# A change to a kernel

A Trainium2 kernel in Tile. Each change is traced through the code before it is run; then its result is given, and at the end why.

## The inputs

The reference program's inputs, by name, type and shape:

~~~text
x: float32 [6250, 256]
src: int32 [200000]
dst: int32 [200000]
edge_attr_3: float32 [200000, 3]
L0_gnn_W: float32 [256, 256]
L0_gnn_a_src: float32 [8, 32]
L0_gnn_a_dst: float32 [8, 32]
L0_gnn_edge_W: float32 [256, 3]
L0_gnn_edge_b: float32 [256]
L0_gnn_bias: float32 [256]
L0_mix_Wq: float32 [256, 256]
L0_mix_bq: float32 [256]
L0_mix_Wk: float32 [256, 256]
L0_mix_bk: float32 [256]
L0_mix_Wv: float32 [256, 256]
L0_mix_bv: float32 [256]
L0_mix_Wo: float32 [256, 256]
L0_mix_bo: float32 [256]
L0_mix_W1: float32 [256, 1024]
L0_mix_b1: float32 [1024]
L0_mix_W2: float32 [1024, 256]
L0_mix_b2: float32 [256]
L0_mix_ln1_g: float32 [256]
L0_mix_ln1_b: float32 [256]
L0_mix_ln2_g: float32 [256]
L0_mix_ln2_b: float32 [256]
L0_ffn_W1: float32 [256, 1024]
L0_ffn_b1: float32 [1024]
L0_ffn_Wg: float32 [1024, 8]
L0_ffn_bg: float32 [8]
L0_ffn_Wd: float32 [8, 1024, 256]
L0_ffn_bd: float32 [8, 256]
~~~

## The kernel

This version passes the check below. Parts that the changes do not touch are left out, as marked.

~~~python
import numpy as np
import concourse.bass as bass
import concourse.tile as tile
from concourse import mybir
from concourse.bass import ds
F32 = mybir.dt.float32
FR = mybir.dt.float32r
F16 = mybir.dt.float16
BF = mybir.dt.bfloat16
I32 = mybir.dt.int32
AF = mybir.ActivationFunctionType
ALU = mybir.AluOpType
AX = mybir.AxisListType
ET = mybir.EngineType
N = 6250
D = 256
# ... lines 17 to 19 left out
NG = 98
NGP = 104
NCP = NGP * 16
ROWC = 13
NSUB = 2 * NG
# ... lines 25 to 28 left out
WG = tuple(int(np.ceil(11.1 * (g + 1) / NG)) + 2 for g in range(NG))
WMAX = max(WG)
WIN = 113
AOFF = WIN - 1
ADUM = 6400
AROWS = ADUM + 256
COMB = ((74, 98), (50, 74), (23, 50), (10, 23), (0, 10))
NB = len(COMB)
PAIRS = tuple(((0,) if p == 24 else (47 - 2 * p, 48 - 2 * p)) for p in range(25))
# ... lines 38 to 44 stand in the diff
XROW = 1282
HID = 1024
NEXP = 8
def rows_of(v):
    return np.ascontiguousarray(np.repeat(v.reshape((4, 4) + v.shape[1:]).swapaxes(0, 1).reshape(v.shape), 8, axis=0))
def host_consts():
# ... lines 51 to 61 left out
    c["side"] = np.concatenate([cp[None, :] < k, cp[None, :] > k], 1).astype(np.float32)
# ... lines 63 to 78 left out
    for k, v in c.items():
        off[k] = (n, n + v.shape[1])
        n += v.shape[1]
        cols.append(v)
    return off, np.ascontiguousarray(np.concatenate(cols, 1).astype(np.float32))
COFF, CONSTS = host_consts()
def host_layout(i):
# ... lines 86 to 104 left out
    for t in range(ROWC):
# ... lines 106 to 112 left out
        rec.append(r.reshape(128, 448))
# ... lines 114 to 125 left out
    cg = [g0 for g0, _ in COMB if g0 > 0]
    a["bound"] = np.array([[first[16 * k] for k in cg] + [last[16 * k + 7] for k in cg] + [first[16 * k] for k in MBG[:-1]]], it)
    fj, lj = first[::8], slast
    ent = np.zeros((64, NB, 4), it)
# ... lines 130 to 136 left out
    a["ent"] = ent.reshape(64, NB * 4)
    a["entR"] = np.ascontiguousarray(ent[:, :, 0].T.reshape(1, NB * 64))
# ... lines 139 to 164 left out
    a["fbg"] = g("L0_ffn_bg").reshape(1, 8)
    a["fWd"] = np.ascontiguousarray(g("L0_ffn_Wd").reshape(8, 8, 128, D).transpose(0, 2, 1, 3).reshape(NEXP * 128, 8 * D))
    a["fbd"] = g("L0_ffn_bd")
    a["tokid"] = np.arange(NP, dtype=np.float32).reshape(NT, 128).T.copy()
    a["srcR"] = np.ascontiguousarray(srcp.reshape(NCP, 128))
    a["dstE"] = np.ascontiguousarray(ch)
# ... lines 171 to 183 stand in the diff
    def step(self, j):
        while True:
            if j["want"] is None:
                r = next(j["job"], None)
                if r is None:
                    j["dead"] = True
                    return False
                j["want"] = r
# ... lines 192 to 209 stand in the diff
                self.new.append(j["held"].pop(i))
            elif k == "take":
                i = next(i for i, h in enumerate(self.new) if h[0] == r[1])
                j.setdefault("held", []).append(self.new.pop(i))
            elif k == "ev":
                ks = r[1] if isinstance(r[1], list) else [r[1]]
                if any(e not in self.events for e in ks):
                    return False
                at = max(self.events[e] for e in ks)
                j["top"], j["base"] = max(j["top"], at), max(j["base"], at)
            elif k == "set":
                self.events[r[1]] = j["top"] + (r[2] if len(r) > 2 else 0)
                self.moved = True
            elif k == "spawn":
                self.spawn(r[1], r[2], j["top"])
# ... lines 225 to 228 left out
    def run(self):
        while self.jobs:
# ... lines 231 to 237 left out
            best = None
            for j in self.jobs:
# ... lines 240 to 242 left out
                ready = j["base"] if len(r) > 2 and r[2] == "i" else j["top"]
                cost = self.switch if len(r) > 3 and r[3] != self.table else 0
                key = (max(ready, self.free.get(r[0], 0)) + 3 * cost, j["rank"])
                if best is None or key < best[0]:
                    best = (key, j, ready, cost)
            if best is None:
                assert not self.jobs, ("stuck", [(j["rank"], j["want"]) for j in self.jobs])
                return
            (start, _), j, ready, cost = best
# ... lines 252 to 257 left out
            if self.log is not None:
                self.log.append((r[0], start, end, j["rank"], j["job"].__name__))
            self.used[r[0]] = self.used.get(r[0], 0) + r[1]
            j["base"] = ready
            j["top"] = max(j["top"], end + self.LAT[r[0]])
# ... lines 263 to 265 left out
class K:
    def __init__(self, ctx, nc, tc, A, out):
        self.ctx, self.nc, self.tc, self.A, self.out = ctx, nc, tc, A, out
        ec = ctx.enter_context
        self.cst = ec(tc.tile_pool(name="cst", bufs=1))
        self.ps = ec(tc.tile_pool(name="ps", bufs=1, space=bass.MemoryType.PSUM))
        self.dr = ec(tc.tile_pool(name="dr", bufs=1, space=bass.MemoryType.DRAM))
        self.plan = Plan(dict(zh=2, aT=2, nu=1, sm=1, d=2, tl=3))
    def c(self, name):
# ... lines 275 to 280 stand in the diff
        self.nc.scalar.activation(hi, src, AF.Copy)
        yield "V", 70 + 1.05 * n
        self.nc.vector.tensor_tensor(lo, src, hi.bitcast(F32) if hi.dtype == FR else hi, op=ALU.subtract)
    def rstd(self, wk, out, var, n, name):
        nc = self.nc
# ... lines 286 to 300 left out
    def first(self, wk):
        nc, A, cst, dr = self.nc, self.A, self.cst, self.dr
        V, S = nc.vector, nc.scalar
        S.preload_act_table_set("natural_log_exp_and_others")
        self.cs = cst.tile([128, CONSTS.shape[1]], F32, name="cs")
        self.ones = cst.tile([128, 128], F32, name="ones")
        V.memset(self.ones, 1.0)
        self.rs = cst.tile([128, NT], F32, name="rs")
        self.nmr = cst.tile([128, NT], F32, name="nmr")
        self.tab = dr.tile([TPAD, TROW], F32, name="tab")
        self.xt = dr.tile([NT, 128, 512], F32, name="xt")
        self.acc = dr.tile([AROWS, 264], F32, name="acc")
        self.fp = dr.tile([NSUB, 264], F32, name="fp")
        self.at = dr.tile([NGP, 36, 512], F32, name="at")
        self.grec = dr.tile([128, NGP, 56], I32, name="grec")
        self.reld = dr.tile([NCP * 128], F16, name="reld")
        self.mrow = dr.tile([NCP, 386], BF, name="mrow")
        self.mrefd = dr.tile([128, NG + 1, 2], F32, name="mrefd")
        self.base = dr.tile([NP, D], F32, name="base")
        self.iow = cst.tile([128, WMAX, 2], F16, name="iow")
        self.rel2 = cst.tile([128, NSUB], F32, name="rel2")
        self.mref = cst.tile([128, NG + 1, 2], F32, name="mref")
        self.flag = cst.tile([1, 1], I32, name="flag")
        self.est = cst.tile([128, 4, D], FR, name="estk")
        self.ad = cst.tile([128, 2], F32, name="ad")
# ... lines 326 to 332 stand in the diff
        V, S, PE = nc.vector, nc.scalar, nc.tensor
        W = wk.tile([128, 2, D], F32, name="Wn", bufs=1)
        WT = wk.tile([128, 2, D], F32, name="WTn", bufs=1)
        acol = wk.tile([128, 2, 2], F32, name="acol", bufs=1)
        yield "D", 600
# ... lines 338 to 345 left out
        V.scalar_tensor_tensor(sq, Wf, 1.0, Wf, op0=ALU.mult, op1=ALU.mult, accum_out=ss[:, 0:1])
# ... lines 347 to 350 left out
        yield ("get", "sm")
        yield "T", 200
        p = self.bank("sm")
        PE.matmul(p[:, 0:2], self.ones, ss, start=True, stop=True)
        t = wk.tile([128, 4], F32, name="p2t", bufs=1)
        b = wk.tile([128, 1], I32, name="p2b", bufs=1)
# ... lines 357 to 362 left out
        yield ("put", "sm")
# ... lines 364 to 370 left out
        V.tensor_single_scalar(b, t[:, 3:4].bitcast(I32), 0x7F800000, op=ALU.bitwise_and)
# ... lines 372 to 374 left out
        for m in range(2):
            yield ("get", "sm")
            pw = self.bank("sm")
# ... lines 378 to 383 left out
            yield ("put", "sm")
        self.weh = wk.tile([128, 2, 264], FR, name="weh", bufs=1)
        self.wel = wk.tile([128, 2, 264], FR, name="wel", bufs=1)
        yield from self.split(we, self.weh, self.wel, 528)
        yield ("set", "we")
    def p_stats(self, wk):
        nc, V = self.nc, self.nc.vector
# ... lines 391 to 398 left out
    def p_batch(self, wk, b, x):
        V = self.nc.vector
        yield ("ev", ("x", b))
        st = wk.tile([128, 7, 2], F32, name="st", bufs=3)
        bs = wk.tile([128, 7, 6], F32, name="bs", bufs=3)
# ... lines 404 to 409 left out
        sl = slice(7 * b, 7 * b + 7)
# ... lines 411 to 414 left out
            yield ("spawn", self.p_tile(wk, 7 * b + k, x[:, k, :]), 7 * b + k)
    def p_tile(self, wk, t, x):
        nc = self.nc
        V, S, PE = nc.vector, nc.scalar, nc.tensor
# ... lines 419 to 421 left out
        S.activation(xn, x, AF.Identity, bias=self.nmr[:, t:t + 1], scale=self.rs[:, t:t + 1])
# ... lines 423 to 452 left out
        V, S = nc.vector, nc.scalar
# ... lines 454 to 464 left out
        V.tensor_tensor(est, est, esa, op=ALU.add)
# ... lines 466 to 473 left out
    def p_index(self, wk):
        nc, A = self.nc, self.A
        V, S, P = nc.vector, nc.scalar, nc.gpsimd
# ... lines 477 to 498 left out
        V.tensor_tensor(self.rel2, sbr, cfs, op=ALU.subtract)
        V.tensor_tensor(self.rel2, self.rel2, pms, op=ALU.subtract)
        on2 = self.ones[0:96, 0:1].to_broadcast([96, 256])
        V.tensor_scalar(self.on2, on2, 1.0, None, op0=ALU.mult)
# ... lines 503 to 528 left out
    def p_block(self, wk, t):
        nc, A = self.nc, self.A
        V, S, P = nc.vector, nc.scalar, nc.gpsimd
# ... lines 532 to 549 left out
        V.tensor_tensor(rq, di, dc(3), op=ALU.subtract)
# ... lines 551 to 560 left out
        V.tensor_tensor(eq, eq, self.c("side").rearrange("p (n c) -> p n c", n=2)[:, :, None, :].to_broadcast([128, 2, 8, 16]), op=ALU.mult)
# ... lines 562 to 578 left out
        ne = wk.tile([128, 128], F32, name="n_jk", bufs=1)
# ... lines 580 to 607 left out
    def prologue(self, mx):
        self.dc = mx.tile([128, 6 * ROWC], I32, name="dc", bufs=1)
        self.bad = self.cst.tile([128, 20], F32, name="bad")
        with self.tc.tile_pool(name="su", bufs=2, side="right") as wk:
            self.first(wk)
            self.nc.scalar.dma_start(self.dc, self.A["dcols"])
            pl = self.plan
            pl.spawn(self.p_weights(wk), -1)
            pl.spawn(self.p_stats(wk), -2)
            pl.spawn(self.p_encoder(wk), 101)
            pl.spawn(self.p_index(wk), 102)
            pl.spawn(self.p_blocks(mx, (12, 11)), 100)
            pl.run()
    def edge_pools(self, wk):
        self.wk = wk
        self.ld, self.gt, self.st, self.oh, self.gi = {}, {}, {}, {}, {}
        self.npair = 0
        self.at4 = [self.wk.tile([128, 512], FR, name=f"at4{k}", bufs=1) for k in range(2)]
        z = self.wk.tile([128, 264], F32, name="z", bufs=1)
        self.nc.vector.memset(z, 0.0)
        self.nc.scalar.dma_start(self.acc.rearrange("(p a) f -> p a f", p=128), z[:, None, :].to_broadcast([128, AROWS // 128, 264]))
        for t in self.at4:
            self.nc.vector.tensor_scalar(t, z[:, 0:1].to_broadcast([128, 512]), self.c("one2"), None, op0=ALU.add)
    def e_loads(self):
        nc, wk = self.nc, self.wk
        t3 = self.tab.bitcast(F16).rearrange("n (s f) -> s n f", s=2)[:, :, 0:256]
        for i in range(NG):
# ... lines 635 to 649 left out
            for q in range(4):
                yield "D", 950
                v = nc.values_load(gi[0:1, 48 + q:49 + q], engines=[ET.SP], min_val=0, max_val=N,
                                   skip_runtime_bounds_check_because="destinations and the padding lie in 0..N")
# ... lines 654 to 668 left out
        nc, wk = self.nc, self.wk
# ... lines 670 to 702 left out
    def e_pair(self, i, q, j, n):
        nc, wk = self.nc, self.wk
        V, S, PE = nc.vector, nc.scalar, nc.tensor
        at4, rb, mk, hw, _ = self.ld[i]
# ... lines 707 to 715 left out
        at = self.st[i]
# ... lines 717 to 737 left out
    def e_softmax(self, i, prs):
        nc, wk = self.nc, self.wk
        g = NG - 1 - i
        V, S, PE = nc.vector, nc.scalar, nc.tensor
# ... lines 742 to 744 left out
        W = WG[g]
# ... lines 746 to 759 left out
        at = self.st.pop(i)
# ... lines 761 to 767 left out
        aT = wk.tile([128, 128], F32, name="a3")
        yield "V", 202
        V.scalar_tensor_tensor(aT, a1, 0.2, a1, op0=ALU.mult, op1=ALU.max)
        th = wk.tile([128, 2], F32, name="th")
        jk = wk.tile([128, 256], F32, name="jk", bufs=1)
# ... lines 773 to 795 left out
        V.tensor_tensor(d, aT, m, op=ALU.subtract)
# ... lines 797 to 800 left out
        S.activation(ex, d, AF.Exp, scale=self.invs)
        yield ("get", "sm")
        xp = self.bank("sm")
# ... lines 804 to 814 left out
        sl = wk.tile([128, 16, W, 8], F16, name="sl", bufs=1)
# ... lines 816 to 823 left out
    def e_aggregate(self, i, s, msk, eh, el, sh, sl):
        nc, wk = self.nc, self.wk
        V, S, PE = nc.vector, nc.scalar, nc.tensor
# ... lines 827 to 830 left out
        W = WG[g]
# ... lines 832 to 849 left out
        for h in range(2):
            yield ("get", "nu")
            nu = self.ps.tile([128, 8, W, 4], F32, name="nu", bufs=1)
# ... lines 853 to 883 left out
        v = nc.values_load(self.ld[i][4][0:1, 52 + s:53 + s], engines=[ET.Activation], min_val=0, max_val=N,
                           skip_runtime_bounds_check_because="destinations and the padding lie in 0..N")
# ... lines 886 to 888 left out
    def edges(self):
        pl = self.plan
# ... lines 891 to 894 left out
    def c_batch(self, wk, b):
        nc, A = self.nc, self.A
        V, S, PE, P = nc.vector, nc.scalar, nc.tensor, nc.gpsimd
# ... lines 898 to 939 left out
        P.indirect_dma_start(out=FR_[:nb], out_offset=None, in_=self.acc, in_offset=bass.IndirectOffsetOnAxis(ap=ix[:nb, 0:1], axis=0))
# ... lines 941 to 970 left out
        for k, R in enumerate((TR, FR_)):
            yield "V", 450
            V.tensor_tensor(R[:nb, 0:256].rearrange("p (h e) -> p h e", h=8), R[:nb, 0:256].rearrange("p (h e) -> p h e", h=8), rt[:nb, k, :, None].to_broadcast([nb, 8, 32]), op=ALU.mult)
            V.tensor_tensor(R[:nb, 256:264], R[:nb, 256:264], rt[:nb, k, :], op=ALU.mult)
        yield "V", 350
        V.tensor_tensor(TR[:nb], TR[:nb], FR_[:nb], op=ALU.add)
        yield ("get", "d")
# ... lines 978 to 984 left out
        yield "P", 1040
        P.indirect_dma_start(out=self.acc, out_offset=bass.IndirectOffsetOnAxis(ap=ix[:nb, 1:2], axis=0), in_=ro[:nb], in_offset=None)
        yield ("set", ("cb", b), 2500)
    def m_weight(self, wk, src, hi, lo, n):
        stg = wk.tile([128, 2048], F32, name="big", bufs=1)
        yield "D", 600
        self.nc.sync.dma_start(stg[:, 0:n], src)
        yield ("set", ("mw", id(hi)), 3000)
        yield ("ev", ("mw", id(hi)))
        st = stg[:, 0:n]
        yield "S", 90 + 0.9 * n
        self.nc.scalar.activation(hi, st, AF.Copy)
        yield "V", 70 + 1.05 * n
        self.nc.vector.tensor_tensor(lo, st, hi.bitcast(F32), op=ALU.subtract)
    def m_prep(self, wk):
        nc, A, V, S, PE, P = self.nc, self.A, self.nc.vector, self.nc.scalar, self.nc.tensor, self.nc.gpsimd
        yield ("ev", "blocks")
        self.wb = wk.tile([128, 2, 2048], FR, name="m_wb", bufs=1)
        self.wkv = [self.wb[:, s, 0:1024].rearrange("p (j f) -> p j f", j=2) for s in range(2)]
        for k, n in enumerate(("Wk", "Wv")):
            w = [self.wkv[s][:, :, 256 * k:256 * k + 256] for s in range(2)]
            yield from self.m_weight(wk, A[n], w[0], w[1], 512)
        br = wk.tile([128, 2048], F32, name="big", bufs=1)[0:96, 0:512]
        self.brow = wk.tile([96, 512], FR, name="m_brow", bufs=1)
# ... lines 1009 to 1012 left out
        yield "V", 300
        V.tensor_tensor(br[64:96, 0:256], br[64:96, 0:256], br[64:96, 256:512], op=ALU.add)
        yield "S", 500
        S.activation(self.brow, br, AF.Copy)
        yield "V", 1700
# ... lines 1018 to 1024 stand in the diff
        V.memset(self.kvacc, 0.0)
        for k in range(2):
            V.memset(self.vt[k], 1.0)
        yield ("spawn", self.x_weights(wk), 1070)
        for t in range(NT):
            if t >= 2:
                yield ("ev", ("a", t - 2))
            yield ("spawn", self.m_a(wk, t), 1000 + t)
        yield ("ev", [("a", NT - 1), ("a", NT - 2), "wd"])
# ... lines 1034 to 1039 left out
        wqo = wk.tile([128, 2, 2, 2, 256], FR, name="m_wqo", bufs=1)
# ... lines 1041 to 1044 left out
        yield from self.m_weight(wk, A["Wq"], f(wq[:, 0]), f(wq[:, 1]), 512)
        yield from self.m_weight(wk, A["Wo"], f(wo[:, 0]), f(wo[:, 1]), 512)
# ... lines 1047 to 1050 left out
        stg = wk.tile([128, 2048], F32, name="big", bufs=1)
        yield "D", 3000
        nc.sync.dma_start(stg, A["W1"])
# ... lines 1054 to 1062 left out
        for j in range(2):
            sj = stg[:, 1024 * j:1024 * j + 1024]
# ... lines 1065 to 1068 left out
        yield ("get", "d")
        d = self.bank("d")
        yield "T", 3500
        for m in range(8):
            for j in range(2):
                PE.matmul(d[:, m:m + 1], stg[:, 1024 * j + 128 * m:1024 * j + 128 * m + 128], lnc[:, 2 + j:3 + j], start=(j == 0), stop=(j == 1))
# ... lines 1075 to 1078 left out
        yield ("spawn", self.m_loads(wk), 1099)
        for p in range(25):
            if p >= 1:
                yield ("ev", ("b1", p - 1))
            yield ("spawn", self.m_b(wk, p), 1100 + p)
        yield ("ev", [("b", p) for p in range(25)])
        yield ("set", "mixed")
    def m_a(self, wk, t):
        nc = self.nc
        V, S, PE = nc.vector, nc.scalar, nc.tensor
# ... lines 1089 to 1106 left out
        S.activation(r, r, AF.Exp, scale=-1.0)
# ... lines 1108 to 1125 left out
    def norm(self, wk, y, sm, nt, name):
        V, S = self.nc.vector, self.nc.scalar
        jk = self.jk
# ... lines 1129 to 1139 left out
        S.activation(a(2), a(2), AF.Exp, scale=-0.5)
        yield "V", 80
        V.tensor_tensor(a(3), a(2), a(2), op=ALU.mult)
# ... lines 1143 to 1145 left out
        V.scalar_tensor_tensor(a(4), a(3), 1.5, a(2), op0=ALU.add, op1=ALU.mult)
        yield "V", 80
        V.tensor_tensor(a(5), a(4), a(0), op=ALU.mult)
# ... lines 1149 to 1164 left out
    def m_b(self, wk, p):
        nc = self.nc
        V, S, PE, P = nc.vector, nc.scalar, nc.tensor, nc.gpsimd
        nt, t0 = len(PAIRS[p]), PAIRS[p][0]
# ... lines 1169 to 1193 left out
        sm = wk.tile([128, 2], F32, name="m_sm", bufs=4)
        for t in range(nt):
# ... lines 1196 to 1206 left out
            at = wk.tile([128, 256], F32, name="m_at", bufs=1)
# ... lines 1208 to 1215 left out
            aT = wk.tile([128, 2, 2, 128], FR, name="m_aT", bufs=1)
# ... lines 1217 to 1243 left out
        xT = wk.tile([128, 2, 2, 256], FR, name="m_xT", bufs=1)
# ... lines 1245 to 1249 left out
        x1 = wk.tile([128, 2, 256], F32, name="m_x1", bufs=1)
# ... lines 1251 to 1269 left out
        sm = wk.tile([128, 2], F32, name="m_sm", bufs=4)
# ... lines 1271 to 1294 left out
    def pow2(self, wk, s, sq, name):
        nc, V, S = self.nc, self.nc.vector, self.nc.scalar
# ... lines 1297 to 1303 left out
        S.activation(t, t, AF.Exp, scale=0.5)
        yield "V", 300
        V.tensor_single_scalar(b, t.bitcast(I32), 0x7F800000, op=ALU.bitwise_and)
# ... lines 1307 to 1309 left out
    def x_weights(self, wk):
        nc, A = self.nc, self.A
        V, S, PE = nc.vector, nc.scalar, nc.tensor
# ... lines 1313 to 1316 left out
        for e in range(9):
            stg = wk.tile([128, 2048], F32, name="m_w2", bufs=1)
            jk = wk.tile([128, 2048], F32, name="m_wqo", bufs=1)
            yield "D", 600, "i"
            nc.sync.dma_start(stg, A["fWd"][128 * e:128 * e + 128] if e < 8 else A["fW1"])
            yield ("set", ("xw", e), 4000)
            yield ("ev", ("xw", e))
            for j in range(2):
                yield "S", 1050, "i"
                S.activation(jk[:, 0:1024], stg[:, 1024 * j:1024 * j + 1024], AF.Square, accum_out=sq[:, 2 * e + j:2 * e + j + 1], scale=1.0 if e < 8 else 32.0)
        yield "V", 100
        V.scalar_tensor_tensor(b[:, 8:16], b[:, 0:8], 2.0, b[:, 0:8], op0=ALU.mult, op1=ALU.mult, accum_out=sq[:, 18:19])
        yield ("get", "d")
# ... lines 1330 to 1337 left out
        wi = yield from self.pow2(wk, self.sw, t[:, 0:1], "x_pw")
        hi = yield from self.pow2(wk, self.sh, t[:, 1:2], "x_ph")
        yield "V", 80
        V.tensor_tensor(self.yi, wi, hi, op=ALU.mult)
        for e in range(8):
            stg = wk.tile([128, 2048], F32, name="m_w2", bufs=1)
            h = wk.tile([128, 2, 2048], F16, name="m_wqo", bufs=1)
            yield "D", 600, "i"
            nc.sync.dma_start(stg, A["fWd"][128 * e:128 * e + 128])
            yield ("set", ("xv", e), 4000)
            yield ("ev", ("xv", e))
            for j in range(2):
                sl = slice(1024 * j, 1024 * j + 1024)
                yield "S", 1050, "i"
                S.activation(h[:, 0, sl], stg[:, sl], AF.Copy, scale=self.sw)
                yield "V", 1200
                V.scalar_tensor_tensor(h[:, 1, sl], stg[:, sl], self.sw, h[:, 0, sl], op0=ALU.mult, op1=ALU.subtract)
            yield "D", 600
            nc.sync.dma_start(self.wdd[e], h.rearrange("p s f -> p (s f)"))
        zr = wk.tile([128, 2048], F32, name="m_w2", bufs=1)
        yield "V", 1400
# ... lines 1359 to 1381 stand in the diff
        nc.sync.dma_start(self.fwg.rearrange("p a b -> p (a b)"), A["fWg"])
        nc.sync.dma_start(self.fbg, A["fbg"].to_broadcast([128, 8]))
        nc.sync.dma_start(self.tok, A["tokid"])
        yield ("set", "xl", 3000)
        yield ("ev", "xl")
        for j in range(2):
            sj = slice(1024 * j, 1024 * j + 1024)
            yield "S", 1050, "i"
            S.activation(fw[:, 0, sj], stg[:, sj], AF.Copy)
            yield "V", 1150
            V.tensor_tensor(fw[:, 1, sj], stg[:, sj], fw[:, 0, sj].bitcast(F32), op=ALU.subtract)
# ... lines 1393 to 1423 stand in the diff
        nc.sync.dma_start(bs[:, 0:nt], self.base[128 * t0:128 * t0 + n].rearrange("(t p) f -> p t f", p=128))
        yield ("set", ("xa", p), 2500)
        yield ("ev", ("xa", p))
        r = wk.tile([128, 2, 8], F32, name="x_r", bufs=2)
        yield "V", 80
        V.tensor_scalar(r[:, 0:nt], ac[:, 0:nt, 256:264], 1e-10, None, op0=ALU.max)
# ... lines 1430 to 1434 left out
        x2 = ac[:, :, 0:256]
        V.tensor_tensor(x2[:, 0:nt].rearrange("p t (h e) -> p t h e", h=8), x2[:, 0:nt].rearrange("p t (h e) -> p t h e", h=8), r[:, 0:nt, :, None].to_broadcast([128, nt, 8, 32]), op=ALU.mult)
        sm = wk.tile([128, 2], F32, name="x_sm", bufs=4)
        for t in range(nt):
            yield "V", 340
            V.scalar_tensor_tensor(x2[:, t], x2[:, t], 1.0, bs[:, t], op0=ALU.mult, op1=ALU.add, accum_out=sm[:, t:t + 1])
        nq = yield from self.norm(wk, x2, sm, nt, "x_n")
        xn = bs
# ... lines 1443 to 1464 stand in the diff
            yield "T", 670, "i"
            k = 0
            for j in range(2):
                for s, w in ((0, 0), (0, 1), (1, 0)):
                    PE.matmul(d[:, 0:n], self.fw1[w][:, j, 128 * m:128 * m + 128], xT[:, s, j, 0:n], start=(k == 0), stop=(k == 5))
                    k += 1
            yield "S", 310, "", "g"
            S.activation(Hf[:, m, 0:n], d[:, 0:n], AF.Gelu, bias=self.fb1[:, m:m + 1])
            yield ("put", "d")
            if m % 4 == 3:
                u = m // 4
                hv = Hf[:, 4 * u:4 * u + 4, 0:n].rearrange("p m (t c) -> p t m c", t=nt)
                for t in range(nt):
                    yield "S", 90 + 460, "i"
                    S.activation(Hh[:, t, 4 * u:4 * u + 4], hv[:, t], AF.Copy, scale=self.sh)
# ... lines 1480 to 1487 stand in the diff
        for u in range(2):
            for v in range(4):
                PE.matmul(lg[32 * v:32 * v + 32, 0:n], self.fwg[:, 4 * u + v, :], Hf[:, 4 * u + v, 0:n], start=(u == 0), stop=(u == 1), tile_position=(0, 32 * v))
        XR = [wk.tile([128, XROW + 6], F32, name=f"x_XR{t}", bufs=1) for t in range(nt)]
        for t in range(nt):
            yield "S", 310, "i"
            S.activation(XR[t][:, 1024:1280], x2[:, t], AF.Copy)
            for s, H in ((0, Hh), (1, Hl)):
# ... lines 1496 to 1502 stand in the diff
        yield ("get", "d")
        d = self.bank("d")
        yield "T", 860
        for t in range(nt):
            PE.matmul(d[:, 8 * t:8 * t + 8], ls[:, 128 * t:128 * t + 128], self.c("sel8"), start=True, stop=True)
# ... lines 1508 to 1510 left out
        sl = slice(0, nt)
        yield "V", 90
        V.tensor_tensor(q[:, 0, sl], d[:, 0:8 * nt].rearrange("p (t e) -> p t e", e=8), self.fbg[:, None, :].to_broadcast([128, nt, 8]), op=ALU.add)
        yield ("put", "d")
        yield "V", 90
        V.tensor_reduce(w[:, 0, sl], q[:, 0, sl], axis=AX.X, op=ALU.max)
        yield "V", 90
        V.tensor_tensor(q[:, 1, sl], q[:, 0, sl], b8(w[:, 0, sl]), op=ALU.subtract)
        yield "S", 130, "", "e"
        S.activation(q[:, 2, sl], q[:, 1, sl], AF.Exp)
        yield "V", 90, "i"
        V.tensor_scalar(q[:, 3, sl], q[:, 1, sl], 0.0, -8.0, op0=ALU.is_equal, op1=ALU.mult)
        yield "V", 90
        V.tensor_tensor(q[:, 3, sl], q[:, 3, sl], self.c("e8")[:, None, :].to_broadcast([128, nt, 8]), op=ALU.add)
        yield "V", 90
        V.tensor_reduce(w[:, 1, sl], q[:, 3, sl], axis=AX.X, op=ALU.min)
        yield "V", 90
        V.tensor_reduce(w[:, 2, sl], q[:, 2, sl], axis=AX.X, op=ALU.add)
        yield "V", 90
        V.tensor_scalar(w[:, 1, sl], w[:, 1, sl], 8.0, None, op0=ALU.add)
        yield "V", 90
        V.reciprocal(w[:, 5, sl], w[:, 2, sl])
        oh = wk.tile([128, 2, 8], BF, name="x_oh", bufs=2)
        yield "V", 90
        V.tensor_tensor(q[:, 4, sl], self.c("e8")[:, None, :].to_broadcast([128, nt, 8]), b8(w[:, 1, sl]), op=ALU.is_equal)
# ... lines 1536 to 1542 left out
        V.tensor_copy(oh[:, sl], q[:, 4, sl])
        if p:
            yield ("ev", ("xr", p - 1))
        yield ("get", "d")
        d = self.bank("d")
        yield "T", 60
        of = oh[:, sl].rearrange("p t e -> p (t e)")
        PE.matmul(d[:, 0:8 * nt], self.triB, of, start=True, stop=True)
        PE.matmul(d[:, 16:16 + 8 * nt], self.onB, of, start=True, stop=True)
        dv = d[:, 0:32].rearrange("p (k t e) -> p k t e", k=2, t=2)
        for t in range(nt):
            yield "V", 90
            V.tensor_tensor(q[:, 5, t], dv[:, 0, t], run, op=ALU.add)
            yield "V", 90
            V.tensor_tensor(run, run, dv[:, 1, t], op=ALU.add)
        yield ("put", "d")
        yield ("set", ("xr", p))
        yield "V", 90
        V.tensor_tensor(q[:, 5, sl], q[:, 5, sl], q[:, 4, sl], op=ALU.mult)
# ... lines 1562 to 1570 left out
        ix = wk.tile([128, 2], I32, name="x_ix", bufs=2)
        yield "V", 90
        V.tensor_copy(ix[:, sl], w[:, 4, sl])
        yield "V", 90
        V.tensor_copy(w[:, 3, sl], self.tok[:, t0:t0 + nt])
        for t in range(nt):
            yield "V", 70
            V.tensor_copy(XR[t][:, 1280:1282], w[:, 3::2, t])
        yield ("set", ("xi", p), 3000)
        yield ("ev", ("xi", p))
        for t in range(nt):
            yield "P", 1040
            P.indirect_dma_start(out=self.reg[rd], out_offset=bass.IndirectOffsetOnAxis(ap=ix[:, t:t + 1], axis=0), in_=XR[t][:, 0:XROW], in_offset=None,
                                 bounds_check=NEXP * REG[rd] - 1, oob_is_err=False)
        yield ("set", ("x1", p), 2500)
    def x_slots(self, wk, r):
        nc, A = self.nc, self.A
        V, S, PE = nc.vector, nc.scalar, nc.tensor
        f = wk.tile([128, 4, 8], F32, name="s_f")
        fi = wk.tile([128, 8], I32, name="s_fi")
        g = wk.tile([128, 2, 8], F32, name="s_g")
        h = wk.tile([128, 4], F32, name="s_h")
        pad = wk.tile([1, 8], I32, name="s_pad", bufs=2)
        st = wk.tile([1, 2, 128], I32, name="s_st", bufs=2)
        io = self.c("pcol")
        e8 = self.c("e8")
        run, reg, R = self.run[:, r], self.reg[r], REG[r]
        yield ("ev", [("x1", p) for p in range(*ROUND[r])])
        yield "V", 1700
        V.scalar_tensor_tensor(f[:, 0], e8, float(R), run, op0=ALU.mult, op1=ALU.add)
        V.tensor_copy(pad, f[0:1, 0])
        V.tensor_scalar(f[:, 0], run, 127.0, None, op0=ALU.add)
        V.tensor_copy(fi, f[:, 0])
        V.tensor_single_scalar(fi, fi, 7, op=ALU.arith_shift_right)
# ... lines 1605 to 1612 left out
        V.tensor_scalar(h[:, 3:4], h[:, 0:1], float(R), None, op0=ALU.mult)
        V.scalar_tensor_tensor(h[:, 3:4], h[:, 1:2], 128.0, h[:, 3:4], op0=ALU.mult, op1=ALU.add)
        V.tensor_scalar(h[:, 3:4], h[:, 3:4], float(-NEXP * R), None, op0=ALU.add)
        V.tensor_tensor(h[:, 3:4], h[:, 3:4], h[:, 2:3], op=ALU.mult)
        V.tensor_scalar(h[:, 3:4], h[:, 3:4], float(NEXP * R), None, op0=ALU.add)
        yield ("get", "d")
# ... lines 1619 to 1623 left out
        V.tensor_copy(st.rearrange("p a b -> p (a b)"), d[0:1, 0:256])
        yield ("put", "d")
        yield "D", 8000
        for e in range(8):
            v = nc.values_load(pad[0:1, e:e + 1], engines=[ET.SP], min_val=0, max_val=NEXP * R - 128,
                               skip_runtime_bounds_check_because="a region has room for all rows and 128 more")
# ... lines 1630 to 1669 stand in the diff
        V.scalar_tensor_tensor(bd, bd, xr[:, 257:258], xr[:, 0:256], op0=ALU.mult, op1=ALU.add)
        yield "P", 1040
        P.indirect_dma_start(out=self.out, out_offset=bass.IndirectOffsetOnAxis(ap=ti, axis=0), in_=bd, in_offset=None,
                             bounds_check=N - 1, oob_is_err=False)
        yield ("set", ("xs", n), 2000)
    def comb_chain(self, wk):
        for b in range(NB):
            yield from self.c_batch(wk, b)
    def general(self, wk):
        nc, A, tc = self.nc, self.A, self.tc
        V, S, PE, P, sy = nc.vector, nc.scalar, nc.tensor, nc.gpsimd, nc.sync
        st = self.dr.tile([AROWS, 272], F32, name="gst")
# ... lines 1682 to 1684 left out
        sy.dma_start(st.rearrange("(p a) f -> p a f", p=128), z[:, None, :].to_broadcast([128, AROWS // 128, 272]))
# ... lines 1686 to 1689 left out
        tf = self.tab.bitcast(F16)
        with tc.For_i(0, NCP, 1) as i:
            sr = wk.tile([128, 1], I32, name="g_sr", bufs=1)
            dc = wk.tile([128, 1], I32, name="g_dc", bufs=1)
            db = wk.tile([128, 128], I32, name="g_db", bufs=1)
            ea = wk.tile([128, 3], F32, name="g_ea", bufs=1)
            sy.dma_start(sr, A["srcR"][ds(i, 1), :].rearrange("o e -> e o"))
            sy.dma_start(dc, A["dstE"][ds(i, 1), :].rearrange("o e -> e o"))
            sy.dma_start(db, A["dstE"][ds(i, 1), :].to_broadcast([128, 128]))
            sy.dma_start(ea, A["attrE"][ds(i, 1), :].rearrange("o (e k) -> (o e) k", k=3))
# ... lines 1700 to 1702 left out
            P.indirect_dma_start(out=gs, out_offset=None, in_=self.tab, in_offset=bass.IndirectOffsetOnAxis(ap=sr, axis=0))
            P.indirect_dma_start(out=gd, out_offset=None, in_=self.tab, in_offset=bass.IndirectOffsetOnAxis(ap=dc, axis=0))
            P.indirect_dma_start(out=so, out_offset=None, in_=st, in_offset=bass.IndirectOffsetOnAxis(ap=dc, axis=0))
            hs = wk.tile([128, 264], F32, name="g_hs", bufs=1)
            hd = wk.tile([128, 264], F32, name="g_hd", bufs=1)
            for o, g in ((hs, gs), (hd, gd)):
                v = g.bitcast(F16)
# ... lines 1710 to 1742 left out
            wi = wk.tile([128, 1], I32, name="g_wi", bufs=1)
# ... lines 1744 to 1754 left out
            ag = self.bank("sm")
# ... lines 1756 to 1759 left out
            P.indirect_dma_start(out=st, out_offset=bass.IndirectOffsetOnAxis(ap=wi, axis=0), in_=sn, in_offset=None, bounds_check=AROWS - 1, oob_is_err=False)
        sy.dma_start(self.acc[AOFF:AOFF + NP], st[0:NP, 0:264])
    def fallback(self):
        nc, tc = self.nc, self.tc
        rv = nc.values_load(self.flag[0:1, 0:1], min_val=0, max_val=1 << 24, skip_runtime_bounds_check_because="a count of misplaced edges")
        with tc.If(rv > 0):
            with tc.tile_pool(name="gk", bufs=1) as wk:
# ... lines 1767 to 1791 stand in the diff
def kernel(**inputs):
    import concourse.bacc as bacc
    from concourse.bass_utils import run_bass_kernel_spmd
    nc = bacc.Bacc("TRN2", target_bir_lowering=False, num_devices=1)
    arrays = {"in_" + k: v for k, v in host_layout(inputs).items()}
# ... lines 1797 to 1802 left out
~~~

## The check

Each version is built for the chip and then run in the instruction-level simulator with its race detector on. The run must end, and the outputs must be finite and agree with the reference within bounds. A version can fail by a data race, a semaphore race, a deadlock, NaN or inf, wrong values, a read of memory that it has not written, or a refusal by the build. The simulator fills memory that was never written with NaN and refuses most reads of bytes that still belong to an earlier tile. Tile gives a tile its slot at its first write; tiles of one tag take their slots in the order in which the code first writes them, while other ready work may be reordered; a deadlock over slots is found when the kernel is built.

## Change 1, to the kernel above

~~~diff
--- before.py
+++ after.py
@@ -38,7 +38,7 @@
 MB = ((0, 10), (10, 18), (18, 23), (23, 24), (24, 25))
 MBG = tuple(g0 for g0, _ in COMB)
 MROW = tuple(128 * PAIRS[p1 - 1][0] for _, p1 in MB)
-ROUND = ((0, 23), (23, 25))
+ROUND = ((0, 10), (10, 20), (20, 25))
 RT = tuple(sum(len(PAIRS[p]) for p in range(*r)) for r in ROUND)
 REG = tuple(128 * (t + 1) for t in RT)
 NSLOT = tuple(t + 7 for t in RT)
@@ -171,13 +171,14 @@
     a["consts"] = CONSTS
     return a
 class Plan:
-    LAT = dict(T=280, S=180, V=140, P=200, D=0)
+    LAT = dict(T=500, S=400, V=300, P=200, D=0)
     switch = 1300
     def __init__(self, slots):
         self.free, self.jobs, self.events = {}, [], {}
         self.slots = {k: [0, [0] * n] for k, n in slots.items()}
         self.n, self.new, self.used, self.log = 0, [], {}, None
         self.table = "e"
+        self.also, self.got = [], {}
     def spawn(self, job, rank, at=0):
         self.n += 1
         self.jobs.append(dict(job=job, rank=(rank, self.n), base=at, top=at, want=None, dead=False))
@@ -192,18 +193,25 @@
             r = j["want"]
             k = r[0]
             if k == "get":
-                s = self.slots[r[1]]
-                at = s[1][s[0] % len(s[1])]
-                if at is None:
+                best = None
+                for name in [r[1]] + (self.also if r[1] == "d" else []):
+                    s = self.slots[name]
+                    at = s[1][s[0] % len(s[1])]
+                    if at is not None and (best is None or at < best[0]):
+                        best = at, name
+                if best is None:
                     return False
+                at, name = best
+                s = self.slots[name]
                 s[1][s[0] % len(s[1])] = None
-                j.setdefault("held", []).append((r[1], s[0] % len(s[1])))
+                j.setdefault("held", []).append((r[1], s[0] % len(s[1]), name))
                 s[0] += 1
+                self.got[r[1]] = name
                 j["top"], j["base"] = max(j["top"], at), max(j["base"], at)
             elif k == "put":
                 i = next(i for i, h in enumerate(j["held"]) if h[0] == r[1])
-                _, n = j["held"].pop(i)
-                self.slots[r[1]][1][n] = j["top"]
+                _, n, name = j["held"].pop(i)
+                self.slots[name][1][n] = j["top"]
                 self.moved = True
             elif k == "give":
                 i = next(i for i, h in enumerate(j["held"]) if h[0] == r[1])
@@ -275,6 +283,7 @@
         lo, hi = COFF[name]
         return self.cs[:, lo:hi]
     def bank(self, name):
+        name = self.plan.got.get(name, name)
         return self.ps.tile([128, 512], F32, name=name, bufs=len(self.plan.slots[name][1]))
     def split(self, src, hi, lo, n):
         yield "S", 90 + n
@@ -326,7 +335,8 @@
         self.invs = cst.tile([128, 1], F32, name="invs")
         self.on2 = cst.tile([96, 256], FR, name="on2")
         self.wdd = dr.tile([NEXP, 128, 4096], F16, name="wdd")
-        self.reg = [dr.tile([NEXP * REG[r] + 128, XROW], F32, name=f"reg{r}") for r in range(2)]
+        self.reg = [dr.tile([NEXP * REG[r] + 128, XROW], F32, name=f"reg{r}") for r in range(len(ROUND))]
+        self.jk = cst.tile([128, 256], F32, name="junk")
         self.sw, self.sh, self.yi = (cst.tile([128, 1], F32, name=k) for k in ("sw", "shd", "yi"))
     def p_weights(self, wk):
         nc, A = self.nc, self.A
@@ -1018,7 +1028,6 @@
         V.tensor_tensor(br, br, self.brow.bitcast(F32), op=ALU.subtract)
         V.tensor_scalar(br, br, self.c("r1")[0:96], None, op0=ALU.mult)
         V.scalar_tensor_tensor(self.brow, self.brow.bitcast(F32), self.c("r0")[0:96], br, op0=ALU.mult, op1=ALU.add)
-        self.jk = wk.tile([128, 256], F32, name="n_jk", bufs=1)
         self.kvacc = wk.tile([128, 2, 129], F32, name="m_kvacc", bufs=1)
         self.vt = [wk.tile([128, 2, 129], F32, name=f"m_vt{k}", bufs=1) for k in range(2)]
         yield "V", 300
@@ -1359,23 +1368,23 @@
         V.memset(zr[:, 0:XROW], 0.0)
         V.memset(zr[:, 1280:1281], 1.0e9)
         yield "D", 600
-        for r in range(2):
+        for r in range(len(ROUND)):
             nc.sync.dma_start(self.reg[r][NEXP * REG[r]:NEXP * REG[r] + 128], zr[:, 0:XROW])
         yield ("set", "wd", 3000)
     def x_prep(self, close):
         nc, A = self.nc, self.A
         V, S, PE = nc.vector, nc.scalar, nc.tensor
-        yield ("ev", "mixed")
+        yield ("ev", [("st", NG - 1, 0), ("st", NG - 1, 1)])
         close()
-        pool = self.tc.tile_pool(name="xm", bufs=1)
+        self.plan.also = ["zh", "aT", "nu", "sm"]
+        pool = self.tc.tile_pool(name="xm", bufs=1, side="right")
         wk = pool.__enter__()
         fw = wk.tile([128, 2, 2048], FR, name="x_fw")
-        stg = wk.tile([128, 2048], F32, name="x_H")
+        stg = wk.tile([128, 2048], F32, name="x_H", bufs=2)
         self.fb1 = wk.tile([128, 8], F32, name="x_b1")
         self.fwg = wk.tile([128, 8, 32], F32, name="x_wg")
         self.fbg = wk.tile([128, 8], F32, name="x_bg")
         self.tok = wk.tile([128, NT], F32, name="x_tok")
-        self.jk = wk.tile([128, 256], F32, name="x_jk")
         yield "D", 3000
         nc.sync.dma_start(stg, A["fW1"])
         nc.sync.dma_start(self.fb1, A["fb1"])
@@ -1393,31 +1402,47 @@
         self.fw1 = [fw[:, s].rearrange("p (j f) -> p j f", j=2) for s in range(2)]
         self.triB = wk.tile([128, 128], BF, name="x_tri")
         self.onB = wk.tile([128, 128], BF, name="x_on")
-        self.run = wk.tile([128, 2, 8], F32, name="x_run")
+        self.run = wk.tile([128, len(ROUND), 8], F32, name="x_run")
         yield "V", 360
         V.tensor_copy(self.triB, self.c("tri"))
         V.tensor_copy(self.onB, self.ones)
         V.memset(self.run, 0.0)
+        yield ("set", "xp")
         for b, (p0, p1) in enumerate(MB):
             yield ("ev", ("cb", b))
             for p in range(p0, p1):
-                if p >= 2:
-                    yield ("ev", ("x1", p - 2))
+                yield ("ev", ("b", p))
+                if p >= 3:
+                    yield ("ev", ("x1", p - 3))
                 yield ("spawn", self.x_first(wk, p), 2000 + p)
-                if p + 1 == ROUND[0][1]:
-                    yield ("spawn", self.x_slots(wk, 0), 2900)
-        yield from self.x_slots(wk, 1)
+        yield ("ev", "xdone")
+        pool.__exit__(None, None, None)
+    def x_rounds(self, close):
+        nc = self.nc
+        yield ("ev", ["mixed", "wd"])
+        close()
+        pool = self.tc.tile_pool(name="xs", bufs=1)
+        wk = pool.__enter__()
+        self.wd = wk.tile([128, 8, 2, 8, 256], F16, name="s_wd")
+        for e in range(8):
+            yield "D", 600
+            nc.sync.dma_start(self.wd[:, e].rearrange("p s m c -> p (s m c)"), self.wdd[e])
+        yield ("set", "xw", 4000)
+        yield ("ev", ["xp", "xw"])
+        for r in range(len(ROUND)):
+            yield from self.x_slots(wk, r)
         yield ("ev", [("xs", n) for n in range(sum(NSLOT))])
+        yield ("set", "xdone")
         pool.__exit__(None, None, None)
     def x_first(self, wk, p):
         nc = self.nc
         V, S, PE, P = nc.vector, nc.scalar, nc.tensor, nc.gpsimd
         nt, t0 = len(PAIRS[p]), PAIRS[p][0]
         n = 128 * nt
-        rd = next(r for r in range(2) if p < ROUND[r][1])
+        rd = next(r for r in range(len(ROUND)) if p < ROUND[r][1])
         run = self.run[:, rd]
-        ac = wk.tile([128, 2, 264], F32, name="x_ac", bufs=2)
-        bs = wk.tile([128, 2, 256], F32, name="x_bs", bufs=2)
+        ac = wk.tile([128, 2, 264], F32, name="x_ac", bufs=3)
+        bs = wk.tile([128, 2, 256], F32, name="x_bs", bufs=3)
         yield "D", 1200
         r0 = AOFF + 128 * t0
         nc.sync.dma_start(ac[:, 0:nt], self.acc[r0:r0 + n].rearrange("(t p) f -> p t f", p=128))
@@ -1443,22 +1468,22 @@
         for t in range(nt):
             yield "S", 310
             S.activation(xn[:, t], x2[:, t], AF.Identity, bias=nq[:, 5, t:t + 1], scale=nq[:, 4, t:t + 1])
-        if p:
-            yield ("ev", ("xT", p - 1))
+        if p >= 2:
+            yield ("ev", ("xT", p - 2))
         yield ("get", "d")
         d = self.bank("d")
         yield "T", 450
         for j in range(2):
             for t in range(nt):
                 PE.transpose(d[:, n * j + 128 * t:n * j + 128 * t + 128], xn[:, t, 128 * j:128 * j + 128], self.c("ident"))
-        xT = wk.tile([128, 2, 2, 256], FR, name="x_xT", bufs=1)
+        xT = wk.tile([128, 2, 2, 256], FR, name="x_xT", bufs=2)
         yield from self.split(d[:, 0:2 * n].rearrange("p (j c) -> p j c", j=2), xT[:, 0, :, 0:n], xT[:, 1, :, 0:n], 2 * n)
         yield ("put", "d")
-        if p:
-            yield ("ev", ("xh", p - 1))
-        Hh = wk.tile([128, 2, 8, 128], F16, name="x_Hh", bufs=1)
-        Hl = wk.tile([128, 2, 8, 128], F16, name="x_Hl", bufs=1)
-        Hf = wk.tile([128, 2048], F32, name="x_H", bufs=1).rearrange("p (m c) -> p m c", m=8)
+        if p >= 2:
+            yield ("ev", ("xh", p - 2))
+        Hh = wk.tile([128, 2, 8, 128], F16, name="x_Hh", bufs=2)
+        Hl = wk.tile([128, 2, 8, 128], F16, name="x_Hl", bufs=2)
+        Hf = wk.tile([128, 2048], F32, name="x_H", bufs=2).rearrange("p (m c) -> p m c", m=8)
         for m in range(8):
             yield ("get", "d")
             d = self.bank("d")
@@ -1480,8 +1505,8 @@
                     yield "V", 610
                     V.scalar_tensor_tensor(Hl[:, t, 4 * u:4 * u + 4], hv[:, t], self.sh, Hh[:, t, 4 * u:4 * u + 4], op0=ALU.mult, op1=ALU.subtract)
         yield ("set", ("xT", p))
-        if p:
-            yield ("ev", ("x1", p - 1))
+        if p >= 2:
+            yield ("ev", ("x1", p - 2))
         yield ("get", "d")
         lg = self.bank("d")
         yield "T", 900
@@ -1496,7 +1521,7 @@
                 yield "D", 600, "i"
                 nc.sync.dma_start(XR[t][:, 512 * s:512 * s + 512].bitcast(F16).rearrange("p (m c) -> p m c", m=8), H[:, t].rearrange("p m c -> p (m c)"), transpose=True)
         yield ("set", ("xh", p))
-        ls = wk.tile([128, 256], F32, name="x_ls", bufs=1)
+        ls = wk.tile([128, 256], F32, name="x_ls", bufs=2)
         yield "S", 275
         S.activation(ls[:, 0:n], lg[:, 0:n], AF.Copy)
         yield ("put", "d")
@@ -1630,40 +1655,38 @@
             nc.sync.dma_start(reg[ds(v, 128)], reg[NEXP * R:NEXP * R + 128])
         for k in range(NSLOT[r]):
             n = k + sum(NSLOT[:r])
-            if n >= 2:
-                yield ("ev", ("xs", n - 2))
+            if n >= 3:
+                yield ("ev", ("xs", n - 3))
             yield ("spawn", self.x_slot(wk, r, k, n, st), 3000 + n)
     def x_slot(self, wk, r, k, n, st):
         nc, A = self.nc, self.A
         V, S, PE, P = nc.vector, nc.scalar, nc.tensor, nc.gpsimd
         reg, R = self.reg[r], REG[r]
-        HT = wk.tile([128, 2, 8, 128], F16, name="s_HT", bufs=2)
-        wd = wk.tile([128, 2, 8, 256], F16, name="s_wd", bufs=2)
-        xr = wk.tile([128, 258], F32, name="s_xr", bufs=2)
-        bd = wk.tile([128, 256], F32, name="s_bd", bufs=2)
-        yield "D", 3000
-        e = nc.values_load(st[0:1, 1, k:k + 1], engines=[ET.SP], min_val=0, max_val=NEXP - 1,
-                           skip_runtime_bounds_check_because="made from the counts of the experts")
-        nc.sync.dma_start(wd.rearrange("p s m c -> p (s m c)"), self.wdd[ds(e, 1)])
-        v = nc.values_load(st[0:1, 0, k:k + 1], engines=[ET.SP], min_val=0, max_val=NEXP * R,
-                           skip_runtime_bounds_check_because="made from the counts of the experts")
+        HT = wk.tile([128, 2, 8, 128], F16, name="s_HT", bufs=3)
+        xr = wk.tile([128, 258], F32, name="s_xr", bufs=3)
+        bd = wk.tile([128, 256], F32, name="s_bd", bufs=3)
+        why = "made from the counts of the experts"
+        yield "D", 2000
+        v = nc.values_load(st[0:1, 0, k:k + 1], engines=[ET.SP], min_val=0, max_val=NEXP * R, skip_runtime_bounds_check_because=why)
         nc.sync.dma_start(HT.rearrange("p a b c -> p (a b) c"), reg.bitcast(F16)[ds(v, 128)][:, 0:2048], transpose=True)
+        nc.sync.dma_start(xr, reg[ds(v, 128)][:, 1024:1282])
+        e = nc.values_load(st[0:1, 1, k:k + 1], engines=[ET.SP], min_val=0, max_val=NEXP - 1, skip_runtime_bounds_check_because=why)
         nc.sync.dma_start(bd, A["fbd"][ds(e, 1)].to_broadcast([128, 256]))
-        nc.sync.dma_start(xr, reg[ds(v, 128)][:, 1024:1282])
-        yield ("set", ("sl", n), 6000)
+        yield ("set", ("sl", n), 4000)
         yield ("ev", ("sl", n))
         yield ("get", "d")
         d = self.bank("d")
-        yield "T", 2650
+        yield "T", 2850
+        e = nc.values_load(st[0:1, 1, k:k + 1], engines=[ET.PE], min_val=0, max_val=NEXP - 1, skip_runtime_bounds_check_because=why)
         q = 0
         for m in range(8):
             for s, w in ((0, 0), (0, 1), (1, 0)):
-                PE.matmul(d[:, 0:256], HT[:, s, m, :], wd[:, w, m, :], start=(q == 0), stop=(q == 23))
+                PE.matmul(d[:, 0:256], HT[:, s, m, :], self.wd[:, ds(e, 1), w, m, :], start=(q == 0), stop=(q == 23))
                 q += 1
         yield "V", 340
         V.scalar_tensor_tensor(bd, d[:, 0:256], self.yi, bd, op0=ALU.mult, op1=ALU.add)
         yield ("put", "d")
-        ti = wk.tile([128, 1], I32, name="s_ti", bufs=2)
+        ti = wk.tile([128, 1], I32, name="s_ti", bufs=3)
         yield "V", 70
         V.tensor_copy(ti, xr[:, 256:257])
         yield "V", 340
@@ -1767,25 +1790,28 @@
                 self.general(wk)
             self.plan0, pl = self.plan, Plan({k: len(v[1]) for k, v in self.plan.slots.items()})
             self.plan = pl
-            for k in ["mixed"] + [("cb", b) for b in range(NB)]:
+            for k in ["mixed", "wd"] + [("cb", b) for b in range(NB)] + [("b", p) for p in range(25)] + [("st", NG - 1, s) for s in range(2)]:
                 pl.events[k] = 0
             pl.spawn(self.x_prep(lambda: None), 2000)
+            pl.spawn(self.x_rounds(lambda: None), 2900)
             pl.run()
 def body(nc, tc, A, out):
     from contextlib import ExitStack
     with ExitStack() as ctx:
         o = K(ctx, nc, tc, A, out)
         ctx.enter_context(tc.manual_schedule())
-        mix = tc.tile_pool(name="mx", bufs=1)
-        mx = mix.__enter__()
-        o.prologue(mx)
-        with tc.tile_pool(name="wk", bufs=2, side="right") as wk:
-            o.edge_pools(wk)
+        with tc.tile_pool(name="cm", bufs=1) as cm:
+            mix = tc.tile_pool(name="mx", bufs=1)
+            mx = mix.__enter__()
+            o.prologue(mx)
+            edge = tc.tile_pool(name="wk", bufs=2, side="right")
+            o.edge_pools(edge.__enter__())
             o.edges()
             o.plan.spawn(o.p_blocks(mx, tuple(range(10, -1, -1))), 0)
-            o.plan.spawn(o.comb_chain(wk), 500)
+            o.plan.spawn(o.comb_chain(cm), 500)
             o.plan.spawn(o.m_prep(mx), 1000)
-            o.plan.spawn(o.x_prep(lambda: mix.__exit__(None, None, None)), 2000)
+            o.plan.spawn(o.x_prep(lambda: edge.__exit__(None, None, None)), 2000)
+            o.plan.spawn(o.x_rounds(lambda: mix.__exit__(None, None, None)), 2900)
             o.plan.run()
         o.fallback()
         return o
~~~

### Trace

1. Hunks in order.
 - `ROUND` goes from two rounds to three. `RT`, `REG`, `NSLOT` follow.
 - `Plan`: larger `LAT`, new `also` and `got`. A "get" of "d" may take a bank of another tag, and `held` entries become 3-tuples.
 - `bank` looks the name up in `got`.
 - `first`: three `reg` DRAM tiles, and `jk` moves to `cst` as "junk". The `n_jk` and `x_jk` tiles of `m_prep` and `x_prep` go.
 - `x_weights`: the zero rows are written for every round.
 - `x_prep`: waits for the edge end instead of "mixed", closes the edge pool, opens `xm` on the right, `x_H` bufs 2, spawns gated by `("b", p)` and `x1` of p-3.
 - New `x_rounds`: pool `xs`, resident `s_wd`, all `x_slots`.
 - `x_first`: `x_ac`, `x_bs` bufs 3; `x_xT`, `x_Hh`, `x_Hl`, `x_H`, `x_ls` bufs 2; waits on p-1 become waits on p-2.
 - `x_slot`: bufs 3, weights from `self.wd` through a PE register.
 - `fallback` gets extra events and a second job. `body` gets pool `cm`, and the closers change hands.

2. Rounds. `PAIRS` has 24 pairs and one single, so RT = (20, 20, 9), REG = (2688, 2688, 1280), NSLOT = (27, 27, 16). `st` is [1, 2, 128], and 27 slots fit. `run` is [128, 3, 8], indexed by r = 0..2. `rd` ranges over `len(ROUND)`. `s_st` has bufs 2: round 2 reuses round 0's slot, and by then round 1's spawn of n = 53 has waited for `("xs", 50)`, well past n = 26. Indices are consistent.

3. Borrowed banks. Is `got` stale when `bank` reads it? `step` processes the get and then calls `next(j["job"])` in the same `while`, and the generator runs straight to `d = self.bank("d")`. No other job steps between. The put finds its entry by `h[0] == r[1]` and frees `self.slots[name]`. The counts zh 2, aT 2, nu 1, sm 1, d 2 make 8 one-bank tiles; `nu` has at most 8·14·4 = 448 fp32, still one bank. `give` and `take` move whole tuples, so the extra field travels with them. Sound.

4. `jk`: written by `norm` from both `m_b` and `x_first`. It is one `cst` tile, so its accesses are tracked as one tile and only serialise. `first` creates it before any reader.

5. Pools. `x_rounds` closes `mx` after "mixed" and "wd"; `m_b` ends at `("b", p)`, collected by `m_prep` before "mixed". `c_batch` now uses `cm`, which outlives both. `s_wd` is 8·2·8·256·2 = 65536 bytes, and `xs` with its triple buffers is about 84 KB; `xm` is also roughly 83 KB. The sizes of `mx` and `cm` depend on lines left out, so no total can be formed. The fallback presets "wd", the `b` and the `st` events, and "xdone" comes from its own `x_rounds`.

6. `x_first`, buffer by buffer, now that two pairs run at once.
 - `x_ac`, `x_bs`: 3 slots, spawn waits `("x1", p - 3)`. Matches.
 - `x_xT`: 2 slots, wait `("xT", p - 2)`. Matches.
 - `x_Hh`, `x_Hl`, `x_H`: 2 slots, wait `("xh", p - 2)`, set after the logits matmuls read `Hf` and after the transposes read `Hh` and `Hl`. `stg` takes the first `x_H` slot, and its readers are emitted before "xp". Matches.
 - `x_ls`: 2 slots, after the wait on `("x1", p - 2)`. Matches.
 - `x_ix`, `x_r`, `x_oh`: bufs 2 already.

7. What else did the old `if p: yield ("ev", ("x1", p - 1))` guard? Right after it stands `XR = [wk.tile([128, XROW + 6], F32, name=f"x_XR{t}", bufs=1) for t in range(nt)]`. That line is in no hunk, so each of the tags `x_XR0` and `x_XR1` still has one slot. The last reader of `XR[t]` is the indirect scatter `in_=XR[t][:, 0:XROW]`, and `x1` is set just after it. Formerly pair p wrote `XR` only after pair p-1's scatter had been emitted. Now pair p waits for p-2, and pair 1 waits for nothing.

8. Can pair 1 really reach `XR` before pair 0 has emitted its scatter? The `x_prep` loop spawns pairs 0, 1, 2 without an `x1` wait, as `if p >= 3` shows. Each waits for `("b", p)`; the edge end is awaited before any of them, and `m_b` ran beside the edges. Pair 0's tail after its XR writes is long: transposes, `ls`, sel8 matmul, then a chain of dependent steps, mostly V steps at 90 plus LAT 300 (add, max, subtract, Exp, is_equal, add, min, reduce, reciprocal, one-hot, the `run` updates, index copies), then `("set", ("xi", p), 3000)`. That is well over 10000 time units. Pair 1's PE work between the transposes and the logits is 450 + 8·670 + 900, about 6700, and shares the engines only in part. The Exp carries table "e" and Gelu table "g" with a penalty of 3·1300, which favours further Gelus of pair 1 over pair 0's Exp. So the plan emits pair 1's `S.activation(XR[t][:, 1024:1280], ...)` ahead of pair 0's `V.tensor_copy(XR[t][:, 1280:1282], ...)` and scatter. Pairs 2 to 24 repeat the situation; pair 2 at this point waits only for pair 0.

9. Consequence on the machine. Pair 1's write to `x_XR0` needs the slot, which is released only after every accessor of pair 0's tile, the scatter included. Pair 1's write stands in the ACT queue, which the Trainium skill's PSUM page calls strict FIFO. If pair 0's `S.activation(q[:, 2, sl], ..., AF.Exp)` is emitted behind it, that Exp cannot run; `w[:, 2]`, `w[:, 5]`, the V copies into `XR` and the scatter depend on it, and the slot is never freed. If pair 0's Exp is already ahead, does the cycle vanish? Only when no pair 1 step that depends on the stalled ACT lies ahead of pair 0's remaining V, PE or P steps on their queues. ACT also serves `m_b` and later pairs, whose V steps wait on it and interleave with pair 0's tail, so that escape is narrow. `manual_schedule` keeps the emitted order, and the slot order of the tag is the order of first writes, so nothing reorders the scatter forward. Neither stale data nor a race results, because Tile makes the write wait.

10. Rest, briefly. `x_slot`: `s_HT`, `s_xr`, `s_bd`, `s_ti` have 3 slots with the wait `("xs", n - 3)`. The tile read through `self.wd[:, ds(e, 1), w, m, :]` is filled for all eight e before "xw", from `wdd`, gated by "wd". Both operands are F16 in SBUF, contraction 128, 256 output columns in one bank. The count-1 dynamic dim leaves 256 contiguous elements; the Trainium skill does not say how a register offset is treated there. `xr` and HT read `reg` after the scatters through tracked DRAM tiles, and two HWDGE transposes on one SP queue are one stream.

11. Weighing. Rounds, banks, gating and `jk` close. The space total stays open but shows no fault. The single-slot `x_XR{t}` with its guard moved from p-1 to p-2 is a definite mismatch, met at build time at pair 1 or soon after. The forecast is a deadlock over slots.

Verdict before the run: it deadlocks (chance of passing: 9 in 100).

### Result

The version deadlocked.

~~~text
DeadlockException: Deadlock detected!
Tile x_XR0_49708 (needed by I-49710, InstActivation from kernel.py::1519) is waiting for a slot of tag 'x_XR0' (without tag= or offset=, a tile's tag is its name) of pool 'xm' (bufs=1); all of that tag's slots are held by x_XR0_49694.
If the tiles on a line above must be live at the same time, raise bufs= for their tag or give some of them another tag.
  line 1825, in kernel: with tile.TileContext(nc) as tc:
~~~

## Trying a fix

Steps 7 to 9 found it: `x_XR0_49708`, first written by I-49710, wants the one slot of tag `x_XR0` in pool `xm`, which `x_XR0_49694`, likely the preceding pair's, still holds. Restoring the p-1 wait needs no space; `x_r` also lags the spawn distance of three.

~~~diff
--- before.py
+++ after.py
@@ -1450,5 +1450,5 @@
         yield ("set", ("xa", p), 2500)
         yield ("ev", ("xa", p))
-        r = wk.tile([128, 2, 8], F32, name="x_r", bufs=2)
+        r = wk.tile([128, 2, 8], F32, name="x_r", bufs=3)
         yield "V", 80
         V.tensor_scalar(r[:, 0:nt], ac[:, 0:nt, 256:264], 1e-10, None, op0=ALU.max)
@@ -1506,6 +1506,6 @@
                     V.scalar_tensor_tensor(Hl[:, t, 4 * u:4 * u + 4], hv[:, t], self.sh, Hh[:, t, 4 * u:4 * u + 4], op0=ALU.mult, op1=ALU.subtract)
         yield ("set", ("xT", p))
-        if p >= 2:
-            yield ("ev", ("x1", p - 2))
+        if p:
+            yield ("ev", ("x1", p - 1))
         yield ("get", "d")
         lg = self.bank("d")
~~~

Pair p now writes `XR` only after the scatters of pair p-1 are emitted, so no instruction that frees the slot stands behind the waiting write. The wait precedes the "get" of "d", so no bank is held during it, and the first layer still overlaps. `x_r` grows by 64 bytes per partition before padding. Open risks are the space total of `xm`, `xs`, `cm` and `mx`, tiles in left-out lines now shared by three pairs, and a fault the deadlock hid. Chance of passing: 66 in 100.

The patched version passed the check.

The run confirms that the deadlock is gone and that no further fault shows in the check; the patched version was not run on a chip. The restored wait cures the fault but orders more than needed: in the emitted order, neighbouring pairs no longer interleave from the logits to the scatter. Two slots for the `x_XR{t}` tags are another place to mend, at the price of space; no run shown tried it. The `x_r` hunk was not tested alone, so its need is unproven.

## Why change 1 failed

The deciding rule comes from the code and the message: a tag needs as many slots as the emission order keeps tiles live, where the last access of the earlier tile depends on work queued behind the waiting first write of the later one. Before the change, `if p: yield ("ev", ("x1", p - 1))` stood ahead of the logits. Since `x1` is set after a pair's scatters, one slot was enough for each `x_XR{t}` tag. A wait at distance p-2 asks for two.

On a chip. The build stops while the instructions are being ordered, so no program exists and nothing reaches a chip.

The trace in hindsight. The forecast was right. Steps 7 and 9 decided it, and they hold.

Step 6's "now that two pairs run at once" is not exact: the spawn gate moved from `("x1", p - 2)` to `("x1", p - 3)`, so three pairs may be in flight. `x_r` is written before the waits on `xT`, `xh` and `x1`, so "bufs 2 already" does not settle it. The patched version gives it three slots, but no run shows that two were too few.

Step 8's naming of pair 1 and its exact order rest partly on left-out lines and on an estimate of the plan; the message does not print which pairs the two tiles belong to. Step 9's "that escape is narrow" was a guess.

The patched version keeps the borrowed banks, the pools and the weight read through a PE register, so the doubts of steps 5 and 10 proved harmless in the check.

To carry over. When a wait in a software pipeline is loosened from p-1 to p-2, list every tag first written after that wait and last read before the awaited event, those outside the diff included, and check that each has slots for the tiles of two pairs, unless another wait keeps those pairs apart.
